# Dedicated step list for the last attention iteration, with the last two shared-weight chunks split earlier

A Trainium2 kernel in raw Bass, reviewed for correctness before it was run.

## The reference

~~~python
import numpy as np
import jax
import jax.numpy as jnp
def _softmax(x, axis=-1):
    return jax.nn.softmax(x, axis=axis)
def _gelu(x):
    return jax.nn.gelu(x, approximate=True)
def _silu(x):
    return jax.nn.silu(x)
def _sigmoid(x):
    return jax.nn.sigmoid(x)
def _layernorm(x, axis=-1, eps=1e-05):
    m = jnp.mean(x, axis=axis, keepdims=True)
    v = jnp.var(x, axis=axis, keepdims=True)
    return (x - m) / jnp.sqrt(v + eps)
def _scatter_add(tgt, idx, src, axis=0):
    return tgt.at[idx].add(src)
def _segment_sum(src, seg, n):
    return jax.ops.segment_sum(src, seg, n)
kernel_name = 'mk_seq_preln_d1_jaxref_r4_d73c2d'
def setup_inputs(seed: int=0):
    np.random.seed(seed)
    _w = jnp.asarray
    def _L0_attn_setup():
        import jax, jax.numpy as jnp
        import numpy as np
        D_MODEL = 256
        NUM_HEADS = 16
        B, S = (1, 1024)
        key = jax.random.key(seed)
        kx, kq, kk, kv, ko = jax.random.split(key, 5)
        std = (1.0 / D_MODEL) ** 0.5
        def trunc(k):
            return std * jax.random.truncated_normal(k, -3.0, 3.0, (D_MODEL, D_MODEL), dtype=jnp.float32)
        return {'x': jax.random.normal(kx, (B, S, D_MODEL), dtype=jnp.float32), 'W_Q': trunc(kq), 'W_K': trunc(kk), 'W_V': trunc(kv), 'W_O': trunc(ko)}
    _L0_attn_in = _L0_attn_setup()
    def _L0_ffn_setup():
        import jax, jax.numpy as jnp
        import numpy as np
        HIDDEN = 256
        MOE_FF = 128
        SHARED_FF = 704
        NUM_EXPERTS = 16
        TOP_K = 2
        NORM_TOPK = True
        key = jax.random.key(seed)
        ks = jax.random.split(key, 8)
        s = 0.02
        return {'layer_input': jax.random.normal(ks[0], (1, 512, HIDDEN), dtype=jnp.float32), 'gate_w': jax.random.normal(ks[1], (NUM_EXPERTS, HIDDEN), dtype=jnp.float32) * s, 'w_gate_up': jax.random.normal(ks[2], (NUM_EXPERTS, HIDDEN, 2 * MOE_FF), dtype=jnp.float32) * s, 'w_down': jax.random.normal(ks[3], (NUM_EXPERTS, MOE_FF, HIDDEN), dtype=jnp.float32) * s, 'shared_w_gate': jax.random.normal(ks[4], (SHARED_FF, HIDDEN), dtype=jnp.float32) * s, 'shared_w_up': jax.random.normal(ks[5], (SHARED_FF, HIDDEN), dtype=jnp.float32) * s, 'shared_w_down': jax.random.normal(ks[6], (HIDDEN, SHARED_FF), dtype=jnp.float32) * s, 'shared_gate_w': jax.random.normal(ks[7], (1, HIDDEN), dtype=jnp.float32) * s}
    _L0_ffn_in = _L0_ffn_setup()
    _d = {'L0_attn_x': _L0_attn_in['x'], 'L0_attn_W_Q': _L0_attn_in['W_Q'], 'L0_attn_W_K': _L0_attn_in['W_K'], 'L0_attn_W_V': _L0_attn_in['W_V'], 'L0_attn_W_O': _L0_attn_in['W_O'], 'L0_ffn_gate_w': _L0_ffn_in['gate_w'], 'L0_ffn_w_gate_up': _L0_ffn_in['w_gate_up'], 'L0_ffn_w_down': _L0_ffn_in['w_down'], 'L0_ffn_shared_w_gate': _L0_ffn_in['shared_w_gate'], 'L0_ffn_shared_w_up': _L0_ffn_in['shared_w_up'], 'L0_ffn_shared_w_down': _L0_ffn_in['shared_w_down'], 'L0_ffn_shared_gate_w': _L0_ffn_in['shared_gate_w']}
    _x0 = _d['L0_attn_x']
    _d['L0_attn_x'] = jax.random.normal(jax.random.fold_in(jax.random.key(seed), 1), (8, 512, 256), dtype=_x0.dtype)
    del _x0
    return _d
def reference(L0_attn_x, L0_attn_W_Q, L0_attn_W_K, L0_attn_W_V, L0_attn_W_O, L0_ffn_gate_w, L0_ffn_w_gate_up, L0_ffn_w_down, L0_ffn_shared_w_gate, L0_ffn_shared_w_up, L0_ffn_shared_w_down, L0_ffn_shared_gate_w):
    def _L0_attn_ref(x, W_Q, W_K, W_V, W_O):
        import jax, jax.numpy as jnp
        import numpy as np
        D_MODEL = 256
        NUM_HEADS = 16
        B, S = (1, 1024)
        Bx, Sx, Dm = x.shape
        H = NUM_HEADS
        d_attn = Dm // H
        Q = x @ W_Q.T
        K = x @ W_K.T
        V = x @ W_V.T
        Q = Q.reshape(Bx, Sx, H, d_attn).transpose(0, 2, 1, 3)
        K = K.reshape(Bx, Sx, H, d_attn).transpose(0, 2, 1, 3)
        V = V.reshape(Bx, Sx, H, d_attn).transpose(0, 2, 1, 3)
        scale = 1.0 / jnp.sqrt(jnp.asarray(d_attn, dtype=x.dtype))
        attn = jnp.einsum('bhqd,bhkd->bhqk', Q, K) * scale
        causal = jnp.tril(jnp.ones((Sx, Sx), dtype=bool))
        attn = jnp.where(causal, attn, jnp.asarray(-jnp.inf, dtype=attn.dtype))
        probs = jax.nn.softmax(attn, axis=-1)
        y = jnp.einsum('bhqk,bhkd->bhqd', probs, V)
        y = y.transpose(0, 2, 1, 3).reshape(Bx, Sx, Dm)
        return y @ W_O.T
    def _L0_ffn_ref(layer_input, gate_w, w_gate_up, w_down, shared_w_gate, shared_w_up, shared_w_down, shared_gate_w):
        import jax, jax.numpy as jnp
        import numpy as np
        HIDDEN = 256
        MOE_FF = 128
        SHARED_FF = 704
        NUM_EXPERTS = 16
        TOP_K = 2
        NORM_TOPK = True
        B, S, D = layer_input.shape
        x = layer_input.reshape(-1, D)
        N = x.shape[0]
        shared = jax.nn.silu(x @ shared_w_gate.T) * (x @ shared_w_up.T) @ shared_w_down.T
        shared = shared * jax.nn.sigmoid(x @ shared_gate_w.T)
        logits = x @ gate_w.T
        probs = jax.nn.softmax(logits.astype(jnp.float32), axis=-1)
        rw, sel = jax.lax.top_k(probs, TOP_K)
        if NORM_TOPK:
            rw = rw / rw.sum(axis=-1, keepdims=True)
        rw = rw.astype(x.dtype)
        combine = jnp.zeros((N, NUM_EXPERTS), x.dtype).at[jnp.arange(N)[:, None], sel].set(rw)
        gu = jnp.einsum('nd,edf->nef', x, w_gate_up)
        g, h = jnp.split(gu, 2, axis=-1)
        h = jax.nn.silu(g) * h
        expert_out = jnp.einsum('nef,efd,ne->nd', h, w_down, combine)
        out = expert_out + shared
        return out.reshape(B, S, D)
    x = L0_attn_x
    x = x + _L0_attn_ref(_layernorm(x, axis=-1), L0_attn_W_Q, L0_attn_W_K, L0_attn_W_V, L0_attn_W_O)
    x = x + _L0_ffn_ref(_layernorm(x, axis=-1), L0_ffn_gate_w, L0_ffn_w_gate_up, L0_ffn_w_down, L0_ffn_shared_w_gate, L0_ffn_shared_w_up, L0_ffn_shared_w_down, L0_ffn_shared_gate_w)
    return x
_drawn_inputs = setup_inputs
def setup_inputs(seed=0):
    import zlib
    import numpy as np
    out = dict(_drawn_inputs(seed))
    spreads = {}
    factors = {'L0_ffn_gate_w': 7.261,
     'L0_ffn_w_gate_up': 6.734,
     'L0_ffn_w_down': 6.73,
     'L0_ffn_shared_w_gate': 4.117,
     'L0_ffn_shared_w_up': 4.06,
     'L0_ffn_shared_w_down': 4.078,
     'L0_ffn_shared_gate_w': 8.0}
    for name, (base, spread) in spreads.items():
        noise = np.random.default_rng([zlib.crc32(name.encode()), seed]).standard_normal(out[name].shape)
        drawn = base * np.exp(spread * noise) if base else spread * noise
        out[name] = jnp.asarray(drawn.astype(out[name].dtype))
    for name, factor in factors.items():
        out[name] = (out[name] * factor).astype(out[name].dtype)
    return out
~~~

## The kernel before

This version passed the check below.

Parts that the change does not touch are left out, as marked.

~~~python
import concourse.bass as bass
from concourse import mybir
from contextlib import ExitStack
P = 128
B, S, D = 8, 512, 256
H, DH = 16, 16
DK = D // P
TB = S // P
NT = B * TB
HU = 8
GH = 4
UNITS = H // HU
GROUPS = HU // GH
STRIP = P // GH
E = 16
LOGITS = E + 1
EPS = 1e-5
NEG = -1.0e30
SCALE = float(DH) ** -0.5
HALVES = 2
SLOTS_U = HU // HALVES
PARTS = 4
ROWS = P // HALVES
PART_M = 3
BANK = 512
PAIRS = 5
PAIR = 2 * BANK
def block_of(head, kt):
    slot, half = divmod(head, HALVES)
    width = (TB - kt) * P
    if kt == 0:
        return slot, half * BANK, width
    if kt == 1:
        return 2 + slot, half * BANK, width
    if kt == 3:
        return 2 + slot, half * BANK + 3 * P, width
    return 4, half * BANK + slot * 2 * P, width
MAX_JOBS = []
for g in range(GROUPS):
    MAX_JOBS += [(qt, (2 * g + s,)) for qt in (3, 2) for s in range(2)] + [(1, (2 * g, 2 * g + 1))]
MAX_JOBS += [(0, (0, 1, 2, 3))]
MAX_SPLIT = [[0, 1, 2, 3, 4, 5], [5, 6, 7, 8, 9, 11]]
BANKS = 8
def phase_steps(it, u, with_max, with_scores, between):
    steps = []
    scored = (it - 1, 1) if u == 0 else (it, 0)
    for g in range(GROUPS):
        for p in range(PAIRS):
            if with_scores:
                steps.append(("S", (*scored, g, p)))
            if with_max:
                steps += [("max", (it, u, n, half)) for n in range(MAX_SPLIT[g][p], MAX_SPLIT[g][p + 1]) for half in range(HALVES)]
            steps += between.get((g, p), [])
    return steps
def steps_of_batch(it):
    before, this, after = it >= 1, it < B, it + 1 < B
    def only(condition, *steps):
        return list(steps) if condition else []
    old, new = it - 1, it + 1
    steps = only(before, ("PV", (old, 1)))
    steps += phase_steps(it, 0, this, before, {(0, 1): only(before, ("oT", (old, 1))),
                                               (0, 3): only(after, ("xT", (new, 0)), ("xT", (new, 1))),
                                               (1, 0): only(after, ("Q", (new, 0))),
                                               (1, 1): only(after, ("K", (new, 0))),
                                               (1, 3): only(before, ("PV", (old, 2)))})
    steps += only(before, ("PV", (old, 3))) + only(this, ("mT", (it, 0)))
    steps += only(after, ("Q", (new, 1))) + only(before, ("oT", (old, 2)), ("oT", (old, 3))) + only(after, ("K", (new, 1)))
    steps += phase_steps(it, 1, this, this, {(0, 1): only(before, ("oTT", (old, 0)), ("oTT", (old, 1))),
                                             (0, 3): only(before, ("O", (old, 0)), ("O", (old, 1)), ("moments_x1", old)),
                                             (1, 0): only(after, ("V", (new, 0))) + only(it == B - 1, ("W", 0)),
                                             (1, 1): only(after, ("V", (new, 1))),
                                             (1, 2): only(it + 2 < B, ("moments_x", it + 2)) + only(it == B - 1, ("W", 1)),
                                             (1, 3): only(this, ("PV", (it, 0)))})
    steps += only(it == B - 1, ("W", 2), ("W", 3)) + only(it >= 2, ("R", old - 1))
    steps += only(before, ("x2T", (old, 0)), ("x2T", (old, 1))) + only(this, ("oT", (it, 0)), ("mT", (it, 1)))
    steps += only(before, ("L", (old, 0)), ("L", (old, 1)))
    steps += only(it == B, ("W", 4), ("W", 5), ("R", old))
    return steps
START_STEPS = [("moments_x", 0)] + [(kind, (0, k)) for kind, k in
                                    (("xT", 0), ("xT", 1), ("Q", 0), ("K", 0), ("Q", 1), ("K", 1), ("V", 0), ("V", 1))] + [("moments_x", 1)]
EMPTIED_BY = {"xT": "dve", "Q": "dve", "K": "dve", "max": "dve", "mT": "act", "V": "act", "oT": "dve", "oTT": "dve",
              "O": "dve", "x2T": "act", "L": "dve"}
BANKS_OF = {"S": HALVES, "PV": 1}
SPLIT_STEPS = ("xT", "Q", "K", "oTT")
class Schedule:
    def __init__(self):
        self.batches = [START_STEPS] + [steps_of_batch(it) for it in range(B + 1)]
        self.steps = [step for part in self.batches for step in part]
        self.place = {step: n for n, step in enumerate(self.steps)}
        assert len(self.place) == len(self.steps)
        self.banked = [(*step, n) for step in self.steps for n in range(BANKS_OF.get(step[0], step[0] in EMPTIED_BY))]
        self.banked_place = {step: n for n, step in enumerate(self.banked)}
        self.totals = {"ready": self.sums(lambda kind: kind in EMPTIED_BY), "hi": self.sums(lambda kind: kind in SPLIT_STEPS)}
        for engine in ("act", "dve"):
            self.totals[engine] = self.sums(lambda kind: EMPTIED_BY.get(kind) == engine)
    def sums(self, counts):
        out = [0]
        for kind, _ in self.steps:
            out.append(out[-1] + bool(counts(kind)))
        return out
    def before(self, what, kind, which):
        return self.totals[what][self.place[kind, which]]
    def upto(self, what, kind, which):
        return self.totals[what][self.place[kind, which] + 1]
    def bank(self, kind, which, n=0):
        return self.banked_place[kind, which, n] % BANKS
    def freed(self, kind, which, n=0):
        if kind == "S":
            b, u, g, p = which
            return "exp", HALVES * (PAIRS * (GROUPS * (UNITS * b + u) + g) + p) + n + 1
        if kind == "PV":
            return "copy", UNITS * GROUPS * which[0] + which[1] + 1
        return EMPTIED_BY[kind], self.upto(EMPTIED_BY[kind], kind, which)
    def bank_before(self, kind, which, n=0):
        place = self.banked_place[kind, which, n] - BANKS
        return self.freed(*self.banked[place]) if place >= 0 else None
def is_number(value, *which):
    return isinstance(value, int) and value in which
class Chain:
    def __init__(self, engine, sem):
        self.engine, self.sem, self.n = engine, sem, 0
    def step(self, instruction):
        instruction.then_inc(self.sem, 1)
        self.n += 1
    def wait(self):
        self.engine.wait_ge(self.sem, self.n)
class Ticks(Chain):
    def __init__(self, engine, sem, tiny):
        super().__init__(engine, sem)
        self.tiny = tiny
    def tick(self):
        if self.n:
            self.wait()
        self.step(self.tiny())
def exact_product(pe, out, stationary, moving, start, stop):
    (s_hi, s_lo), (m_hi, m_lo) = stationary, moving
    pe.matmul(out, s_hi, m_hi, start=start, stop=False)
    pe.matmul(out, s_hi, m_lo, start=False, stop=False)
    return pe.matmul(out, s_lo, m_hi, start=False, stop=stop)
def build_attention(nc, ctx, ident, stacks, projected, w_lo, x, wq, wk, wv, wo, gates, shared_up, shared_down, logits_all, top, index,
                    qk_dram, x1_dram, xn2_dram, xg_dram):
    f32, f32r, bf16 = mybir.dt.float32, mybir.dt.float32r, mybir.dt.bfloat16
    ALU, ACT, AX = mybir.AluOpType, mybir.ActivationFunctionType, mybir.AxisListType
    def sb(name, shape, dt):
        return ctx.enter_context(nc.sbuf_tensor(name, shape, dt))
    def ps(name, shape):
        return ctx.enter_context(nc.psum_tensor(name, shape, f32))
    def sem(name):
        return ctx.enter_context(nc.semaphore(name))
    w_hi = sb("w_hi", [P, 4, DK, D], f32r)
    gates_sb = sb("gates_sb", [P, DK, LOGITS], f32)
    ident16 = sb("ident16", [P, P], bf16)
    mask16 = sb("mask16", [P, P], bf16)
    minus_half = sb("minus_half", [P, TB], f32)
    zeros = sb("zeros", [P, D], f32)
    xb = sb("xb", [P, TB, D], f32)
    xn = sb("xn", [P, TB, D], f32)
    xT_hi = sb("xT_hi", [P, DK, S], f32r)
    xT_lo = sb("xT_lo", [P, DK, S], f32r)
    even = stacks[:, :].rearrange("p (n s t) -> p n s t", n=2 * UNITS, s=SLOTS_U)
    qk = projected[:, :].rearrange("p (u op part t) -> p u op part t", u=UNITS, op=2, part=2)
    qk_sb = [qk[:, u] for u in range(UNITS)]
    q_st = [[even[:, 2 * u], sb(f"q_st{u}", [P, SLOTS_U, S], f32r)] for u in range(UNITS)]
    k_st = [[even[:, 2 * u + 1], sb(f"k_st{u}", [P, SLOTS_U, S], f32r)] for u in range(UNITS)]
    up_parts, down_parts, stage, xn_f, _ = ffn_views(stacks, projected, w_lo)
    chunks = []
    for src, (hi, lo) in ((shared_up, up_parts), (shared_down, down_parts)):
        width = FF if src is shared_up else EW
        for first in range(0, src.shape[1], width):
            cols = slice(first, first + width)
            chunks.append((src[:, cols], hi[:, cols], lo[:, cols]))
    assert len(chunks) == 6
    v_aug = [sb(f"v_aug{n}", [P, TB, H, STRIP], f32) for n in range(2)]
    probs = sb("probs", [P, GROUPS, PAIRS * PAIR], f32)
    wstage = probs[:, 0, 0:4 * DK * D].rearrange("p (n k d) -> p n k d", n=4, k=DK)
    const_rows = probs[0:P // PARTS, 1, 0:2 * SLOTS_U * S].rearrange("p (op n) -> p op n", op=2)
# ... lines 177 to 183 left out
    xn2 = sb("xn2", [P, TB, D], f32)
    x2T = sb("x2T", [P, DK, S], f32)
    stats = [sb(f"stats{n}", [P, TB, 6], f32) for n in range(2)]
    mean_var = [sb(f"mean_var{n}", [P, TB, 2], f32) for n in range(2)]
    rstd = [sb(f"rstd{n}", [P, TB], f32) for n in range(2)]
    pool_scratch, dve_scratch = sb("pool_scratch", [1, 1], f32), sb("dve_scratch", [1, 1], f32)
    ps_w = ps("ps_w", [P, BANKS, BANK])
    weights_in, gates_in = [sem(f"weights_in{n}") for n in range(4)], sem("gates_in")
    w_hi_made, w_lo_made = sem("w_hi_made"), sem("w_lo_made")
    zeros_made, rows_made, const_rows_out = sem("zeros_made"), sem("rows_made"), sem("const_rows_out")
    zero_rows_out = sem("zero_rows_out")
    x_in, xres_in = sem("x_in"), sem("xres_in")
    moments_done = [sem(f"moments_done{n}") for n in range(2)]
    rstd_done, xn_done, xn2_done = sem("rstd_done"), sem("xn_done"), sem("xn2_done")
    work_ready = sem("work_ready")
    freed = {"act": sem("freed_by_act"), "dve": sem("freed_by_dve")}
    hi_done = sem("hi_done")
    stack_out = sem("stack_out")
    stack_in = [sem(f"stack_in{u}") for u in range(UNITS)]
    max_row_in = [sem(f"max_row_in{u}") for u in range(UNITS)]
    scores_ready, exp_done, mask_done = sem("scores_ready"), sem("exp_done"), sem("mask_done")
    pv_done, o_copied = sem("pv_done"), sem("o_copied")
    emptied = {**freed, "exp": exp_done, "copy": o_copied}
    x1_out, xn2_out = sem("x1_out"), sem("xn2_out")
    shared_in, shared_hi, shared_lo = [sem("shared_in0"), sem("shared_in1")], sem("shared_hi"), sem("shared_lo")
    first_in = sem("first_in")
    dve_chain, pool_chain, dve_ticks, pool_ticks = (sem(n) for n in ("dve_chain", "pool_chain", "dve_ticks", "pool_ticks"))
    x_v = x.rearrange("b (t p) d -> b p t d", p=P)
    x1_v = x1_dram.rearrange("(b t p) d -> b p t d", b=B, p=P)
    xn2_v = xn2_dram.rearrange("(b t p) d -> b p t d", b=B, p=P)
    plan = Schedule()
    Q_PARTS, K_PARTS = (0, 0, 1), (0, 1, 0)
    WRITES_U, READS_U = 6, 2
    POOL_CONSTS = 9
    ZERO_DMAS = MOE_TILES // 4
    def stacks_ready(b):
        return 16 * READS_U * (b + 1)
    def rows_ready(b):
        return 16 * HALVES * (b + 1)
    def weight_view(tile, n, u):
        cols = tile[:, u * P:(u + 1) * P]
        return cols.rearrange("p (h d s) -> p h d s", h=HALVES, d=DH) if n < 2 else cols
    def weight_source(n, k, u):
        cols = wstage[:, n, k, u * P:(u + 1) * P]
        return cols.rearrange("p (s h d) -> p h d s", h=HALVES, d=DH) if n < 2 else cols
    block = ctx.enter_context(nc.Block())
    @block.sync
    def _(sp):
        def stack_out_of_sbuf(b, u):
            sp.wait_ge(freed["dve"], plan.freed("K", (b, u))[1])
            if b:
                sp.wait_ge(stack_in[u], stacks_ready(b - 1))
            for op, parts in enumerate((Q_PARTS, K_PARTS)):
                rows = qk_dram[u, op].rearrange("(hd n) s t -> hd s n t", n=PARTS)
                for n, part in enumerate(parts):
                    sp.dma_start(rows[:, :, n, :], qk_sb[u][:, op, part].bitcast(f32)).then_inc(stack_out, 16)
        def stack_back(b, u):
            sp.wait_ge(stack_out, 16 * WRITES_U * (UNITS * b + u + 1))
            if b == 0 and u == 0:
                sp.wait_ge(const_rows_out, 32 * UNITS)
            if b >= 2:
                sp.wait_ge(scores_ready, GROUPS * PAIRS * (UNITS * (b - 2) + u + 1))
            for op, dst in enumerate((q_st[u][b % 2], k_st[u][b % 2])):
                sp.dma_start(dst[:, :, :].bitcast(f32), qk_dram[u, op]).then_inc(stack_in[u], 16)
        def max_rows(b, u):
            sp.wait_ge(freed["act"], plan.freed("mT", (b, u))[1])
            for half in range(HALVES):
                row = half * ROWS + PART_M
                sp.dma_start(q_st[u][b % 2][row:row + 1].bitcast(f32).rearrange("o s t -> o (s t)"),
                             max_row[u][half * SLOTS_U:(half + 1) * SLOTS_U, :].bitcast(f32)).then_inc(max_row_in[u], 16)
        def zero_rows(n):
            if n == 0:
                sp.wait_ge(zeros_made, 1)
            sp.dma_start(xg_dram[n * 4:(n + 1) * 4].rearrange("t p d -> p t d"), zeros[:, :].unsqueeze(1).to_broadcast([P, 4, D])).then_inc(zero_rows_out, 16)
        def shared_weights(n):
            src, hi, _ = chunks[n]
            if n == 0:
                sp.wait_ge(scores_ready, GROUPS * PAIRS * UNITS * (B - 1))
                sp.wait_ge(stack_out, 16 * WRITES_U * UNITS * B)
            if n >= 2:
                sp.wait_ge(shared_lo, n - 1)
            sp.dma_start(stage[:, n % 2, 0:src.shape[1]], src).then_inc(shared_in[n % 2], 16)
        def body(it):
            before, this, after = it >= 1, it < B, it + 1 < B
            if it + 2 < B:
                sp.wait_ge(xn_done, it + 2)
                sp.dma_start(xb[:, :, :], x_v[it + 2]).then_inc(x_in, 16)
            if before:
                if it >= 2:
                    sp.wait_ge(x1_out, 16 * (it - 1))
                    sp.wait_ge(xn2_done, it - 1)
                sp.dma_start(x1[:, :, :], x_v[it - 1]).then_inc(xres_in, 16)
            if after:
                stack_out_of_sbuf(it + 1, 0)
            if this:
                max_rows(it, 0)
            if it == B - 1:
                shared_weights(0)
                shared_weights(1)
                sp.wait_ge(xn2_out, 16)
                sp.dma_start(xn_f, xn2_v[0]).then_inc(first_in, 16)
            if after:
                stack_back(it + 1, 0)
                stack_out_of_sbuf(it + 1, 1)
                stack_back(it + 1, 1)
            if before:
                sp.wait_ge(freed["dve"], plan.freed("O", (it - 1, 1))[1])
                sp.dma_start(x1_v[it - 1], x1[:, :, :]).then_inc(x1_out, 16)
            for n in range(it * 3, min(it * 3 + 3, ZERO_DMAS)):
                zero_rows(n)
            if it == B - 1:
                shared_weights(2)
                shared_weights(3)
            if this:
                max_rows(it, 1)
            if it == B:
                shared_weights(4)
                shared_weights(5)
            if before:
                sp.wait_ge(xn2_done, it)
                sp.dma_start(xn2_v[it - 1], xn2[:, :, :]).then_inc(xn2_out, 16)
        sp.dma_start(xb[:, :, :], x_v[0]).then_inc(x_in, 16)
        for n, w in enumerate((wq, wk, wv, wo)):
            sp.dma_start(wstage[:, n], w).then_inc(weights_in[n], 16)
        sp.dma_start(gates_sb[:, :, :], gates).then_inc(gates_in, 16)
        sp.wait_ge(rows_made, 2)
        for u in range(UNITS):
            for op in range(2):
                sp.dma_start(qk_dram[u, op].rearrange("(hd n) s t -> n hd (s t)", n=PARTS)[PART_M], const_rows[:, op]).then_inc(const_rows_out, 16)
        sp.wait_ge(xn_done, 1)
        sp.dma_start(xb[:, :, :], x_v[1]).then_inc(x_in, 16)
        for u in range(UNITS):
            stack_out_of_sbuf(0, u)
            stack_back(0, u)
        for it in range(B + 1):
            body(it)
        sp.wait_ge(x1_out, 16 * B)
        sp.wait_ge(xn2_out, 16 * B)
        sp.wait_ge(zero_rows_out, 16 * ZERO_DMAS)
        sp.wait_ge(first_in, 16)
    @block.gpsimd
    def _(pool):
        chain = Chain(pool, pool_chain)
        ticks = Ticks(pool, pool_ticks, lambda: pool.tensor_tensor(out=pool_scratch[:, 0:1], in0=minus_half[0:1, 0:1],
                                                                   in1=minus_half[0:1, 0:1], op=ALU.add))
        def layer_norm(n, source, target, apply=True):
            mv = mean_var[n]
            chain.step(pool.tensor_scalar(out=rstd[n][:, :], in0=mv[:, :, 1], scalar1=EPS, scalar2=None, op0=ALU.add))
            chain.wait()
            power = pool.tensor_tensor(out=rstd[n][:, :], in0=rstd[n][:, :], in1=minus_half[:, :], op=ALU.pow)
            if not apply:
                power.then_inc(rstd_done, 1)
                return
            chain.step(power)
            chain.wait()
            ticks.tick()
            for t in range(TB):
                out = pool.tensor_scalar(out=target[:, t, :], in0=source[:, t, :], scalar1=mv[:, t, 0:1],
                                         scalar2=rstd[n][:, t:t + 1], op0=ALU.subtract, op1=ALU.mult)
            return out
        def masks(b, group):
            G, g = b * UNITS * GROUPS + group, group % GROUPS
            for p in range(PAIRS):
                pool.wait_ge(exp_done, HALVES * (PAIRS * G + p + 1))
                ticks.tick()
                v = probs[:, g, p * PAIR:(p + 1) * PAIR]
                for first_col, step, number in [[(0, BANK, 2)], [(0, BANK, 2), (3 * P, BANK, 2)], [(0, 2 * P, 4)]][(p >= 2) + (p >= 4)]:
                    diagonal = v.rearrange("p (k n) -> p k n", n=step)[:, :, first_col:first_col + P]
                    masked = pool.affine_select(out=diagonal, in_=diagonal, compare_op=ALU.is_ge, fill=0.0, base=0,
                                                pattern=[[0, number], [1, P]], channel_multiplier=-1)
                masked.then_inc(mask_done, 1)
        def norm_x(b):
            pool.wait_ge(moments_done[0], b + 1)
            ticks.tick()
            pool.wait_ge(work_ready, plan.upto("ready", "xT", (b - 1, 1)))
            layer_norm(0, xb, xn).then_inc(xn_done, 1)
        def norm_x1(b):
            pool.wait_ge(moments_done[1], b + 1)
            if b:
                pool.wait_ge(xn2_out, 16 * b)
                pool.wait_ge(work_ready, plan.upto("ready", "x2T", (b - 1, 1)))
            ticks.tick()
            if b < B - 1:
                layer_norm(1, x1, xn2).then_inc(xn2_done, 1)
            else:
                layer_norm(1, x1, xn2, apply=False)
        chain.step(pool.memset(minus_half[:, :], -0.5))
        chain.step(pool.memset(ident[:, :], 0.0))
        chain.step(pool.memset(ident16[:, :], 0.0))
        chain.step(pool.memset(mask16[:, :], 0.0))
        chain.wait()
        for m in (ident, ident16):
            chain.step(pool.affine_select(out=m[:, :], in_=m[:, :], compare_op=ALU.not_equal, fill=1.0, base=0,
                                          pattern=[[-1, P]], channel_multiplier=1))
        chain.step(pool.affine_select(out=mask16[:, :], in_=mask16[:, :], compare_op=ALU.is_ge, fill=NEG, base=0,
                                      pattern=[[-1, P]], channel_multiplier=1))
        pool.wait_ge(moments_done[0], 1)
        ticks.tick()
        layer_norm(0, xb, xn, apply=False)
        pool.memset(const_rows[:, 0], 0.0).then_inc(rows_made, 1)
        pool.memset(const_rows[:, 1], 1.0).then_inc(rows_made, 1)
        for n in range(2):
            chain.step(pool.memset(v_aug[n][:, :, :, DH:STRIP], 1.0))
        pool.memset(zeros[:, :], 0.0).then_inc(zeros_made, 1)
        def shared_lower(n):
            _, hi, lo = chunks[n]
            pool.wait_ge(shared_hi, n + 1)
            pool.tensor_tensor(out=lo, in0=stage[:, n % 2, 0:hi.shape[1]], in1=hi.bitcast(f32), op=ALU.subtract).then_inc(shared_lo, 1)
        for it in range(B + 1):
            if it + 1 < B:
                norm_x(it + 1)
            if it >= 1:
                masks(it - 1, 2)
                masks(it - 1, 3)
            if it < B:
                masks(it, 0)
            if it >= 1:
                norm_x1(it - 1)
            if it == B - 1:
                shared_lower(0)
                shared_lower(1)
            if it < B:
                masks(it, 1)
            if it == B - 1:
                shared_lower(2)
                shared_lower(3)
        shared_lower(4)
        shared_lower(5)
    @block.scalar
    def _(act):
        def split_weights(n):
            act.wait_ge(weights_in[n], 16)
            for k in range(DK):
                for u in range(UNITS):
                    act.activation(weight_view(w_hi[:, n, k], n, u), weight_source(n, k, u), ACT.Copy).then_inc(w_hi_made, 1)
        def step(kind, which):
            if kind in EMPTIED_BY and kind not in ("max", "oT", "O", "L"):
                act.wait_ge(work_ready, plan.upto("ready", kind, which))
                bank = ps_w[:, plan.bank(kind, which), :]
            if kind == "xT":
                act.activation(xT_hi[:, which[1], :], bank, ACT.Copy).then_inc(hi_done, 1)
            elif kind == "Q":
                if which[0]:
                    act.wait_ge(stack_out, 16 * WRITES_U * (UNITS * (which[0] - 1) + which[1] + 1))
                act.activation(qk_sb[which[1]][:, 0, 0, :], bank, ACT.Copy, scale=SCALE).then_inc(hi_done, 1)
            elif kind == "K":
                act.activation(qk_sb[which[1]][:, 1, 0, :], bank, ACT.Copy).then_inc(hi_done, 1)
            elif kind == "oTT":
                act.activation(oT_hi[:, which[1], :], bank, ACT.Copy).then_inc(hi_done, 1)
            elif kind == "mT":
                b, u = which
                if b:
                    act.wait_ge(max_row_in[u], rows_ready(b - 1))
                act.activation(max_row[u][:, :], bank[0:HU, :], ACT.Copy).then_inc(freed["act"], 1)
            elif kind == "V":
                b, n = which
                act.activation(v_aug[b % 2][:, 2 * n:2 * n + 2, :, 0:DH], bank.rearrange("p (t h d) -> p t h d", t=2, h=H), ACT.Copy)\
                   .then_inc(freed["act"], 1)
            elif kind == "x2T":
                act.activation(x2T[:, which[1], :], bank, ACT.Copy).then_inc(freed["act"], 1)
            elif kind == "S":
                b, u, g, p = which
                G = GROUPS * (UNITS * b + u) + g
                if p == 0 and G >= GROUPS:
                    act.wait_ge(pv_done, G - GROUPS + 1)
                act.wait_ge(scores_ready, PAIRS * G + p + 1)
                for half in range(HALVES):
                    act.activation(probs[:, g, p * PAIR + half * BANK:p * PAIR + (half + 1) * BANK],
                                   ps_w[:, plan.bank(kind, which, half), :], ACT.Exp).then_inc(exp_done, 1)
            elif kind == "PV":
                b, group = which
                G = UNITS * GROUPS * b + group
                act.wait_ge(pv_done, G + 1)
                if G >= 2:
                    act.wait_ge(work_ready, plan.upto("ready", "oT", ((G - 2) // (UNITS * GROUPS), (G - 2) % (UNITS * GROUPS))))
                act.activation(o_raw[:, G % 2, :], ps_w[:, plan.bank(kind, which), :], ACT.Copy).then_inc(o_copied, 1)
            elif kind == "W":
                hi = chunks[which][1]
                act.wait_ge(shared_in[which % 2], 16 * (which // 2 + 1))
                act.activation(hi, stage[:, which % 2, 0:hi.shape[1]], ACT.Copy).then_inc(shared_hi, 1)
        for n in range(4):
            split_weights(n)
        for part in plan.batches:
            for kind, which in part:
                step(kind, which)
    @block.vector
    def _(dve):
        ticks = Ticks(dve, dve_ticks, lambda: dve.memset(dve_scratch[:, :], 0.0))
        chain = Chain(dve, dve_chain)
        def normalised(n, source, target, done):
            for t in range(TB):
                out = dve.tensor_scalar(out=target[:, t, :], in0=source[:, t, :], scalar1=mean_var[n][:, t, 0:1],
                                        scalar2=rstd[n][:, t:t + 1], op0=ALU.subtract, op1=ALU.mult)
            out.then_inc(done, 1)
        def moments(n, source):
            for t in range(TB):
                chain.step(dve.bn_stats(out=stats[n][:, t, :], in_=source[:, t, :]))
            chain.wait()
            ticks.tick()
            for t in range(TB):
                out = dve.bn_aggr(out=mean_var[n][:, t, :], in_=stats[n][:, t, :])
            out.then_inc(moments_done[n], 1)
        def lower(kind, which, hi_part, lo_part, scale=1.0):
            dve.wait_ge(hi_done, plan.upto("hi", kind, which))
            dve.scalar_tensor_tensor(out=lo_part, in0=ps_w[:, plan.bank(kind, which), :], scalar=scale,
                                     in1=hi_part.bitcast(f32), op0=ALU.mult, op1=ALU.subtract).then_inc(freed["dve"], 1)
        def step(kind, which):
            if kind in ("max", "oT", "O", "L"):
                dve.wait_ge(work_ready, plan.upto("ready", kind, which))
                bank = ps_w[:, plan.bank(kind, which), :]
            if kind == "xT":
# ... lines 495 to 497 left out
            elif kind == "K":
                lower(kind, which, qk_sb[which[1]][:, 1, 0, :], qk_sb[which[1]][:, 1, 1, :])
            elif kind == "oTT":
                lower(kind, which, oT_hi[:, which[1], :], oT_lo[:, which[1], :])
            elif kind == "max":
# ... lines 503 to 505 left out
                dve.tensor_reduce(out=neg_max[u][:, qt, first:first + len(heads)],
                                  in_=bank[:, 0:len(heads) * width].rearrange("p (h n) -> p h n", h=len(heads)),
                                  axis=AX.X, op=ALU.max, negate=True).then_inc(freed["dve"], 1)
            elif kind == "oT":
                dve.wait_ge(freed["dve"], plan.before("dve", kind, which))
                v = bank.rearrange("p (t h c) -> p t h c", t=TB, h=GH)
# ... lines 512 to 522 left out
            elif kind == "moments_x":
                dve.wait_ge(x_in, 16 * (which + 1))
                moments(0, xb)
            elif kind == "moments_x1":
                dve.wait_ge(freed["dve"], plan.freed("O", (which, 1))[1])
                moments(1, x1)
# ... lines 529 to 553 left out
        for n in range(2, 4):
            split_weights(n)
        for kind, which in START_STEPS[1:]:
            step(kind, which)
        for part in plan.batches[1:]:
            for kind, which in part:
                step(kind, which)
    @block.tensor
    def _(pe):
# ... lines 563 to 613 left out
        def p_v(b, group):
            G, g = UNITS * GROUPS * b + group, group % GROUPS
            out = bank_for("PV", (b, group))
            pe.wait_ge(mask_done, PAIRS * (G + 1))
            for kt in range(TB):
                for hh in range(GH):
# ... lines 620 to 629 left out
        def step(kind, which):
# ... lines 631 to 645 left out
            elif kind == "V":
                project_tokens(kind, which, (xT_hi, xT_lo), 2)
            elif kind == "PV":
                b, group = which
                if group == 0:
                    pe.wait_ge(freed["act"], plan.freed("V", (b, 1))[1])
                p_v(b, group)
            elif kind == "oT":
                G = UNITS * GROUPS * which[0] + which[1]
# ... lines 655 to 658 left out
                made.then_inc(work_ready, 1)
            elif kind == "oTT":
                if which[1] == 0:
                    pe.wait_ge(freed["dve"], plan.freed("oT", (which[0], 3))[1])
                transposed(kind, which, o_tok)
            elif kind == "O":
                if which[1] == 0:
                    pe.wait_ge(freed["dve"], plan.freed("oTT", (which[0], 1))[1])
                project_tokens(kind, which, (oT_hi, oT_lo), 3)
            elif kind == "x2T":
                if which[1] == 0:
                    pe.wait_ge(xn2_done, which[0] + 1)
                transposed(kind, which, xn2)
            elif kind == "L":
                if which[1] == 0:
                    pe.wait_ge(freed["act"], plan.freed("x2T", (which[0], 1))[1])
                out = bank_for(kind, which)
                for t in (2 * which[1], 2 * which[1] + 1):
                    for k in range(DK):
                        made = pe.matmul(out[:, (t % 2) * LOGITS:(t % 2 + 1) * LOGITS], x2T[:, k, t * P:(t + 1) * P], gates_sb[:, k, :],
                                         start=k == 0, stop=k == DK - 1)
                made.then_inc(work_ready, 1)
        pe.wait_ge(pool_chain, 7)
        pe.wait_ge(w_lo_made, 2 * DK * UNITS)
        pe.wait_ge(gates_in, 16)
        for kind, which in START_STEPS:
            if (kind, which) == ("V", (0, 0)):
                pe.wait_ge(w_lo_made, 4 * DK * UNITS)
            step(kind, which)
        for part in plan.batches[1:]:
            for kind, which in part:
                step(kind, which)
FF = 704
FT = (FF + P - 1) // P
FF_LAST = FF - (FT - 1) * P
F = 128
EW = DK * 2 * F + D
UP_COLS, DOWN_COLS = DK * 2 * FF, FT * D
MOE_TILES = (2 * B * S + E * (P - 1)) // P
MOE_TILES += -MOE_TILES % 4
MOE_TILES += -MOE_TILES % 8
TILE_PAIRS = MOE_TILES // 2
FOUR = 4
assert TILE_PAIRS % FOUR == 0
X_BANK, UP_BANK, H_BANK, Y_BANK = 0, 2, 4, 6
RANK_BANK, COUNT_BANK = 6, 7
RANK_READ = 4
SLOTS = MOE_TILES * P
HALF = B // 2
PER = E // HALF
# ... lines 709 to 716 left out
def build_ffn(nc, ctx, stacks, projected, w_lo, logits_all, top, index, slots, experts_of_four, weight, gate, x1_dram, xn2_dram, xg_dram, yg_dram, y1_dram,
              ident, experts, out):
    f32, f32r, bf16 = mybir.dt.float32, mybir.dt.float32r, mybir.dt.bfloat16
    ALU, ACT, AX = mybir.AluOpType, mybir.ActivationFunctionType, mybir.AxisListType
    def sb(name, shape, dt=f32):
        return ctx.enter_context(nc.sbuf_tensor(name, shape, dt))
    def sem(name):
        return ctx.enter_context(nc.semaphore(name))
# ... lines 725 to 756 left out
    ps = ctx.enter_context(nc.psum_tensor("ps_f", [P, 8, BANK], f32))
# ... lines 758 to 777 left out
    SCATTERS = 2 * TB * 16
# ... lines 779 to 973 left out
    def _(dve):
# ... lines 975 to 1129 left out
        def second_half(b, more):
            old = b - HALF
            def add_old(t):
                if t == 0:
                    dve.wait_ge(y1_in, 16 * (old + 1))
                add_first(old * 2 * TB + t, t, old * TB + t, y1)
                add_second(old * 2 * TB + t, t, old * TB + t, y1)
            shared(b, more, add_old)
            dve.wait_ge(y_done, TB * (b + 1))
# ... lines 1139 to 1263 left out
def block_program(nc, x, wq, wk, wv, wo, gates, shared_up, shared_down, experts, out):
    f32, i32 = mybir.dt.float32, mybir.dt.int32
    dram = lambda name, shape: nc.dram_tensor(name, shape, f32).ap()
# ... lines 1267 to 1269 left out
    with ExitStack() as whole:
        sb = lambda name, shape, dt: whole.enter_context(nc.sbuf_tensor(name, shape, dt))
# ... lines 1272 to 1284 left out
def kernel(L0_attn_x, L0_attn_W_Q, L0_attn_W_K, L0_attn_W_V, L0_attn_W_O, L0_ffn_gate_w, L0_ffn_w_gate_up, L0_ffn_w_down,
# ... lines 1286 to 1305 left out
    args = [nc.dram_tensor(n, a.shape, mybir.dt.from_np(a.dtype), kind="ExternalInput").ap() for n, a in arrays.items()]
    out = nc.dram_tensor("out", (B, S, D), mybir.dt.float32, kind="ExternalOutput").ap()
# ... lines 1308 to 1311 left out
~~~

## The change

The final iteration has no Q, K or V projections or maxima left, so the general interleaving in `steps_of_batch` suits it badly. A separate `last_steps()` orders the last batch by hand: scores first, with P·V and the output transposes between them, then the output projection, second norm, logits and routing. The last two shared-weight chunks are loaded, rounded and lowered while the tensor engine still works on attention. The sync and GpSimd programs move the matching load and subtraction steps earlier.

~~~diff
--- before.py
+++ after.py
@@ -73,9 +73,15 @@
                                              (1, 3): only(this, ("PV", (it, 0)))})
     steps += only(it == B - 1, ("W", 2), ("W", 3)) + only(it >= 2, ("R", old - 1))
     steps += only(before, ("x2T", (old, 0)), ("x2T", (old, 1))) + only(this, ("oT", (it, 0)), ("mT", (it, 1)))
     steps += only(before, ("L", (old, 0)), ("L", (old, 1)))
-    steps += only(it == B, ("W", 4), ("W", 5), ("R", old))
+    return steps
+def last_steps():
+    b = B - 1
+    scores = [[("S", (b, 1, g, p)) for p in range(PAIRS)] for g in range(GROUPS)]
+    steps = scores[0][0:3] + [("PV", (b, 1))] + scores[0][3:] + [("oT", (b, 1))] + scores[1][0:2] + [("PV", (b, 2))] + scores[1][2:]
+    steps += [("W", 4), ("oT", (b, 2)), ("W", 5), ("PV", (b, 3)), ("oT", (b, 3)), ("oTT", (b, 0)), ("oTT", (b, 1)), ("O", (b, 0)), ("O", (b, 1))]
+    steps += [("moments_x1", b), ("x2T", (b, 0)), ("x2T", (b, 1)), ("L", (b, 0)), ("L", (b, 1)), ("R", b)]
     return steps
 START_STEPS = [("moments_x", 0)] + [(kind, (0, k)) for kind, k in
                                     (("xT", 0), ("xT", 1), ("Q", 0), ("K", 0), ("Q", 1), ("K", 1), ("V", 0), ("V", 1))] + [("moments_x", 1)]
 EMPTIED_BY = {"xT": "dve", "Q": "dve", "K": "dve", "max": "dve", "mT": "act", "V": "act", "oT": "dve", "oTT": "dve",
@@ -83,9 +89,9 @@
 BANKS_OF = {"S": HALVES, "PV": 1}
 SPLIT_STEPS = ("xT", "Q", "K", "oTT")
 class Schedule:
     def __init__(self):
-        self.batches = [START_STEPS] + [steps_of_batch(it) for it in range(B + 1)]
+        self.batches = [START_STEPS] + [steps_of_batch(it) for it in range(B)] + [last_steps()]
         self.steps = [step for part in self.batches for step in part]
         self.place = {step: n for n, step in enumerate(self.steps)}
         assert len(self.place) == len(self.steps)
         self.banked = [(*step, n) for step in self.steps for n in range(BANKS_OF.get(step[0], step[0] in EMPTIED_BY))]
@@ -267,8 +273,11 @@
             before, this, after = it >= 1, it < B, it + 1 < B
             if it + 2 < B:
                 sp.wait_ge(xn_done, it + 2)
                 sp.dma_start(xb[:, :, :], x_v[it + 2]).then_inc(x_in, 16)
+            if it == B:
+                shared_weights(4)
+                shared_weights(5)
             if before:
                 if it >= 2:
                     sp.wait_ge(x1_out, 16 * (it - 1))
                     sp.wait_ge(xn2_done, it - 1)
@@ -295,11 +304,8 @@
                 shared_weights(2)
                 shared_weights(3)
             if this:
                 max_rows(it, 1)
-            if it == B:
-                shared_weights(4)
-                shared_weights(5)
             if before:
                 sp.wait_ge(xn2_done, it)
                 sp.dma_start(xn2_v[it - 1], xn2[:, :, :]).then_inc(xn2_out, 16)
         sp.dma_start(xb[:, :, :], x_v[0]).then_inc(x_in, 16)
@@ -396,8 +402,11 @@
                 masks(it - 1, 2)
                 masks(it - 1, 3)
             if it < B:
                 masks(it, 0)
+            if it == B:
+                shared_lower(4)
+                shared_lower(5)
             if it >= 1:
                 norm_x1(it - 1)
             if it == B - 1:
                 shared_lower(0)
@@ -406,10 +415,8 @@
                 masks(it, 1)
             if it == B - 1:
                 shared_lower(2)
                 shared_lower(3)
-        shared_lower(4)
-        shared_lower(5)
     @block.scalar
     def _(act):
         def split_weights(n):
             act.wait_ge(weights_in[n], 16)
~~~

## The check

The check is the build for the chip, then a run in the instruction-level simulator with its race detector on. The run must end, and the outputs must be finite and agree with the reference within bounds. The ways it can end:

A. it passes
B. a data race: two accesses to the same memory (SBUF, PSUM or DRAM) that nothing orders, a PSUM bank conflict among them
C. a semaphore race: a wait that different increments can meet, or an increment or clear that is not ordered with a wait and can change what the wait sees
D. deadlock or hang: instructions wait on each other for ever, whether the build finds the cycle, the simulator stops, or the run times out
E. NaN or inf turns up in an output or on the way
F. wrong values: finite, but they differ from the reference by more than the check allows
G. a read of memory that was never written or still holds another tile's data, or an access out of bounds
H. the build refuses the kernel: no space, an operand or instruction that the hardware rules do not allow, or a check of the builder such as low-precision accumulation
I. the chip stops the program with an error

## The review, before the run

**Step inventory: the least trusted place.** `Schedule` now uses `steps_of_batch(it)` for `range(B)` plus `last_steps()`. The old iteration `it == B` had `old = 7` and produced these steps:
- PV(7,1..3), S(7,1,·,·), oT(7,1..3), oTT(7), O(7) and `moments_x1` 7;
- `only(it >= 2, ("R", old - 1))`, which is R(6);
- x2T(7), L(7), W4, W5 and R(7).

`last_steps()` contains all of these except R(6). Iteration 7 has `old = 6`, so its `("R", old - 1)` gives R(5). The list therefore holds R(0)..R(5) and R(7), and R(6) is emitted nowhere.

The only completeness check is `assert len(self.place) == len(self.steps)`. It catches duplicates, not omissions. R is not in `EMPTIED_BY`, owns no bank and counts in no total, so no wait value taken from `plan` counts it and no lookup fails.

The body of R is not shown. The step runs once per batch after `L`, and `build_attention` receives `logits_all, top, index`. R is therefore very likely the top-k step that fills `top` and `index`. Batch 6's entries would stay unwritten, and `build_ffn` takes both tensors. The simulator fills unwritten memory with NaN, so the routing weights of 512 tokens become NaN. The integer indices are garbage as well.

**Deadlock in the new order.** ACT on S(7,1,1,0) has G=31 and waits for `pv_done` 30, which is PV(7,1), earlier in PE order. PV(7,2) needs `mask_done` 155, and its exps come from S(7,1,0,·), already issued. The copy of PV(7,3) waits for oT(7,1), also earlier. PV(7,3) needs mask 160; ACT finishes all S before W4, and Pool runs `masks(7,3)` before `shared_lower(4)`. Safe.

**Banks.** Counting from S(7,1,0,0) as slots 0 and 1, PV(7,1) is slot 6 and reuses L(6,0). S(7,1,1,1) takes slots 14 and 15, reusing PV(7,1) and half of S(7,1,0,3). PV(7,3) is slot 24 and reuses PV(7,2). Each emptier depends only on earlier steps, and all engines read the same `plan`. Safe.

**Shared-weight semaphores.** `shared_weights(4)` and `(5)` wait for `shared_lo` 3 and 4, from `shared_lower(2)` and `(3)` in Pool iteration 7. Those need W2 and W3, which are in batch 7. W4 and W5 wait for 48 on their own slot semaphore, and three loads per slot give exactly 48. Pool's lowers 4 and 5 wait for `shared_hi` 5 and 6. Neither W4 nor W5 depends on `norm_x1(7)`, so moving the lowers ahead of it makes no cycle. The later x1 load of batch 7 is only delayed.

**`stage` reuse.** `shared_lo >= n - 1` means Pool has read the slot. Pool itself waited for ACT's `shared_hi`, so both readers are done before the DMA overwrites it. Safe.

**Early write of the down parts.** W4 and W5 now precede O(7), which still reads the low part of wo. `ffn_views` is hidden, so an overlap with `w_lo` cannot be excluded. The sizes do not require one: up needs 5632 columns, down 3072, and `xn_f` 1024. Down plus `xn_f` equals the 4096 columns of `projected`, and up plus `stage` fits the 8192 of `stacks`. The n == 0 waits already free both regions. A small race risk remains.

**`probs` and `o_raw` reuse.** The guards `pv_done >= G - GROUPS + 1` and the oT wait for G-2 hold in the new order.

**How it surfaces.** The run should finish, since no wait counts R. The first visible sign should be NaN from `top` in the routing weights. The same event could be reported as an unwritten read, or the garbage indices could produce an out-of-range scatter.

Chances: A 4%, B 6%, C 1%, D 3%, E 47%, F 6%, G 31%, H 1%, I 1%.

Forecast: E

## The result

The version read memory that it had not written, or went out of bounds.

~~~text
RuntimeError: Attempt to read data for sbuf tensor top (id: 12) accessed memory that's partially uninitialized
~~~

## The repair

A later version passed the same check. Against the failing version:

~~~diff
--- before.py
+++ after.py
@@ -72,19 +72,19 @@
                                              (1, 2): only(it + 2 < B, ("moments_x", it + 2)) + only(it == B - 1, ("W", 1)),
                                              (1, 3): only(this, ("PV", (it, 0)))})
     steps += only(it == B - 1, ("W", 2), ("W", 3)) + only(it >= 2, ("R", old - 1))
     steps += only(before, ("x2T", (old, 0)), ("x2T", (old, 1))) + only(this, ("oT", (it, 0)), ("mT", (it, 1)))
     steps += only(before, ("L", (old, 0)), ("L", (old, 1)))
     return steps
 def last_steps():
     b = B - 1
     scores = [[("S", (b, 1, g, p)) for p in range(PAIRS)] for g in range(GROUPS)]
-    steps = scores[0][0:3] + [("PV", (b, 1))] + scores[0][3:] + [("oT", (b, 1))] + scores[1][0:2] + [("PV", (b, 2))] + scores[1][2:]
+    steps = scores[0][0:3] + [("PV", (b, 1)), ("R", b - 1)] + scores[0][3:] + [("oT", (b, 1))] + scores[1][0:2] + [("PV", (b, 2))] + scores[1][2:]
     steps += [("W", 4), ("oT", (b, 2)), ("W", 5), ("PV", (b, 3)), ("oT", (b, 3)), ("oTT", (b, 0)), ("oTT", (b, 1)), ("O", (b, 0)), ("O", (b, 1))]
     steps += [("moments_x1", b), ("x2T", (b, 0)), ("x2T", (b, 1)), ("L", (b, 0)), ("L", (b, 1)), ("R", b)]
     return steps
 START_STEPS = [("moments_x", 0)] + [(kind, (0, k)) for kind, k in
                                     (("xT", 0), ("xT", 1), ("Q", 0), ("K", 0), ("Q", 1), ("K", 1), ("V", 0), ("V", 1))] + [("moments_x", 1)]
 EMPTIED_BY = {"xT": "dve", "Q": "dve", "K": "dve", "max": "dve", "mT": "act", "V": "act", "oT": "dve", "oTT": "dve",
               "O": "dve", "x2T": "act", "L": "dve"}
 BANKS_OF = {"S": HALVES, "PV": 1}
 SPLIT_STEPS = ("xT", "Q", "K", "oTT")
~~~

## Why

**The fault.** The change replaces the ninth call of `steps_of_batch` with a hand-written list and loses one step. Before the change the schedule used `[steps_of_batch(it) for it in range(B + 1)]`, with `it` from 0 to 8.

The routing step came from two places. The line `only(it >= 2, ("R", old - 1))`, with `old = it - 1`, gives R(it - 2), so trips 2 to 8 gave R(0) to R(6). The tail `only(it == B, ("W", 4), ("W", 5), ("R", old))` gave R(7).

After the change the calls stop at `it = 7`, where the same line gives R(5). `last_steps()` sets `b = B - 1`, and its one R step is `("R", b)`, which is R(7). R(6) is emitted nowhere.

**Why the build accepts it.** R is not in `EMPTIED_BY`, `BANKS_OF` or `SPLIT_STEPS`. It owns no bank and enters none of the totals in `plan`, so no slot or count in `plan` shifts when it is absent. `assert len(self.place) == len(self.steps)` finds a repeated step, not a missing one.

**How the message arises.** The body of R is left out of the listing. The evidence that it writes `top` is the message together with the repair: `sbuf tensor top (id: 12)` was "partially uninitialized", which fits one batch of eight left unwritten, and putting back R(6) alone made the version pass. A later read of `top` that covers the entries of batch 6 then stops the simulator.

**The repair.** It is one line: `("PV", (b, 1)), ("R", b - 1)` in `last_steps()`. `b - 1` is 6, so all eight R steps exist again, once each. L(6,0) and L(6,1) stand at the end of the `it = 7` list, so R(6) comes after the logits of its batch in the common step order.

The step takes no bank and changes no total, so every bank and every wait value taken from `plan` in the failing version stays as it was. This cures the fault: the missing work is done, and the repaired version's outputs agreed with the reference.

The rest of the original change has nothing to do with the fault. The earlier `shared_weights(4)` and `(5)`, the earlier `shared_lower(4)` and `(5)`, and the new order of S, PV, oT and W all remain in the version that passed.

**Not settled.** The evidence does not show which instruction read `top`, or whether `index` had the same hole. Nor does it show whether R(6) had to stand at that exact place; in the new order no other place after L(6,1) was run. In the version before the change, which passed, R(6) stood later, just before x2T(7,0).

## On a chip

Yes, going by the code: no step routes the 512 tokens of batch 6, so a chip would use whatever SBUF held in that part of `top`, and the outputs that depend on it would most likely be wrong, with nothing in the printed code to stop the program. This was not run on a chip, and nothing shown says what those bytes would hold.

## The review in hindsight

The review found the cause exactly. The step inventory compared the old `it == B` list with `last_steps()`, saw that `it = 7` gives only R(5), noted that the assert catches duplicates but not omissions, and named `top`, together with `index`, as left unwritten for batch 6.

It chose E, and the result is G. The step that went wrong is "The run should finish, since no wait counts R. The first visible sign should be NaN from `top` in the routing weights." That treats the unwritten read as something the run survives until a NaN shows. By its own finding, the read of never-written entries of `top` has to come before any NaN computed from them, and the simulator objected at that read. The review itself noted that "The same event could be reported as an unwritten read" and gave G 31%, but ranked the consequence above the event that precedes it.

The work on deadlock, banks and the shared-weight semaphores agrees with the repaired version, which keeps all of that code and passed.

## What to carry to other kernels

When the last trip of a generated schedule is replaced by a hand-written list, expand the old trip with its real index and tick off every step, above all lagging ones such as `old - 1` that carry work from an earlier trip. A uniqueness assert proves nothing about completeness; compare the set of steps of each kind with the set of batches. Steps that own no bank and enter no count can vanish without a build error or a hang, so look for them first. If such a step is the first writer of part of a buffer, expect this simulator, in most cases, to stop at the first read of that part, before any NaN reaches an output.
